# A change to a kernel

A Trainium2 kernel in raw Bass. Each change is traced through the code before it is run; then its result is given, and at the end why.

## The inputs

The reference program's inputs, by name, type and shape:

~~~text
x: float32 [16, 128, 256]
ctx_1024: float32 [16, 128, 256]
g_xattn: float32 [2]
g_ffn: float32 [2]
L0_xattn_Wq: float32 [256, 256]
L0_xattn_bq: float32 [256]
L0_xattn_Wk: float32 [256, 256]
L0_xattn_bk: float32 [256]
L0_xattn_Wv: float32 [256, 256]
L0_xattn_bv: float32 [256]
L0_xattn_Wo: float32 [256, 256]
L0_xattn_bo: float32 [256]
L0_ffn_shared_w1: float32 [512, 256]
L0_ffn_shared_w2: float32 [256, 512]
L0_ffn_expert_w1: float32 [8, 512, 256]
L0_ffn_expert_w2: float32 [8, 256, 512]
L0_ffn_router_w: float32 [8, 256]
L0_ffn_ln_gamma: float32 [256]
L0_ffn_ln_beta: float32 [256]
L1_xattn_gamma_media: float32 [256]
L1_xattn_beta_media: float32 [256]
L1_xattn_gamma_lat: float32 [256]
L1_xattn_beta_lat: float32 [256]
L1_xattn_Wq: float32 [256, 1024]
L1_xattn_bq: float32 [1024]
L1_xattn_Wkv: float32 [256, 2048]
L1_xattn_bkv: float32 [2048]
L1_xattn_Wo: float32 [1024, 256]
L1_xattn_bo: float32 [256]
L1_ffn_proj_w: float32 [8, 256]
L1_ffn_proj_b: float32 [8]
L1_ffn_expert_bias: float32 [8]
L1_ffn_fc1_w: float32 [8, 512, 256]
L1_ffn_fc1_b: float32 [8, 512]
L1_ffn_fc2_w: float32 [8, 256, 512]
L1_ffn_fc2_b: float32 [8, 256]
L1_ffn_sh1_w: float32 [1024, 256]
L1_ffn_sh1_b: float32 [1024]
L1_ffn_sh2_w: float32 [256, 1024]
L1_ffn_sh2_b: float32 [256]
~~~

## The kernel

This version passes the check below. Parts that the changes do not touch are left out, as marked.

~~~python
from contextlib import ExitStack
import concourse.bass as bass
from concourse import mybir
F32 = mybir.dt.float32
F32R = mybir.dt.float32r
BF16 = mybir.dt.bfloat16
I32 = mybir.dt.int32
U32 = mybir.dt.uint32
ALU = mybir.AluOpType
ACT = mybir.ActivationFunctionType
AX = mybir.AxisListType
P = 128
LN_EPS = 1e-5
PARTS3 = ((0, 0), (0, 1), (1, 0))
def at_least(eng, sem, value):
# ... lines 16 to 31 stand in the diff
    def step(self, ins):
        ins.then_inc(self.sem, 1)
        self.n += 1
        self.eng.wait_ge(self.sem, self.base + self.n)
def norm_length(twice):
    return 15 + (twice > 0)
# ... lines 38 to 52 left out
        ins = dve.scalar_tensor_tensor(out=v[:, 0:twice], in0=a[:, 0:twice], scalar=LN_EPS, in1=v[:, 0:twice], op0=ALU.mult, op1=ALU.add)
# ... lines 54 to 64 left out
def norm_steps(dve, s, stats, mean, rstd, tmp, twice):
    for n in range(norm_length(twice)):
        s.step(norm_step(dve, n, stats, mean, rstd, tmp, twice))
def program(nc, A, out):
    NB, S, D = A["x"].shape
    assert S == P and D == 256
    KD = D // P
    ctx = ExitStack()
    def sb(name, shape, dt=F32, where=ctx, side="left"):
        return where.enter_context(nc.sbuf_tensor(name, shape, dt, side=side))
    def ps(name, shape, dt=F32, where=ctx):
        return where.enter_context(nc.psum_tensor(name, shape, dt))
    def sem(name, where=ctx):
        return where.enter_context(nc.semaphore(name))
    with ctx:
        x_sb = sb("x_sb", [P, NB, D])
        m1 = sorted_tokens(nc, A, NB, D)
        rows = sb("rows", [P, NB, m1["ROW"]])
        ctx_sb = rows[:, :, 0:D]
        ident = sb("ident", [P, P])
        gates = sb("gates", [P, 4])
        mean, rstd, stats = sb("mean", [P, 2 * NB]), sb("rstd", [P, 2 * NB]), sb("stats", [P, 2 * NB, 6])
        nt2 = [sb(f"norm_tmp{i}", [P, 2 * NB]) for i in range(3)]
        (x_mean, c_mean), (x_rstd, c_rstd) = ((t[:, 0:NB], t[:, NB:2 * NB]) for t in (mean, rstd))
        x_stats, c_stats = stats[:, 0:NB, :], stats[:, NB:2 * NB, :]
        nt = [t[:, 0:NB] for t in nt2]
# ... lines 91 to 97 stand in the diff
                      s1=sb("m0_s1", [P, NE + 1, KF], F32, early), s2=sb("m0_s2", [P, NE + 1, D], F32, early),
                      gamma=sb("m0_gamma", [P, KD], F32, early), beta=sb("m0_beta", [P, KD], F32, early),
                      router=sb("m0_router", [P, KD, NE], F32, early), zeros=sb("m0_zeros", [P, D], F32, early),
# ... lines 101 to 116 stand in the diff
    NH = 16
    HD = D // NH
    NG = 4
    NQK, NV = 3, 4
    NE, F = A["L0_ffn_expert_w1"].shape[:2]
    KF = F // P
    NHALF, NRAW = 2 * (NE + 1), 3
    w1t, w2t, s1, s2, ones, zeros, xg = (m0[n] for n in ("w1t", "w2t", "s1", "s2", "ones", "zeros", "xg"))
# ... lines 125 to 145 left out
        raw = [sb(f"t_raw{i}", [P, KF * D], F32, c) for i in range(NRAW)]
# ... lines 147 to 157 left out
        psX = ps("a0_psX", [P, 4, P], F32, c)
# ... lines 159 to 257 left out
                def step(t):
                    if due(t + 1):
                        below(t + 1)
                    if there(t + 3):
                        residual(t + 3)
# ... lines 263 to 309 left out
                def keep(h):
                    e, w, _ = half(h)
                    act.wait_ge(s["turned"], h + 1)
                    dst = w1t[:, e, :, :].rearrange("p k f -> p (k f)") if w == 0 else w2t[:, e, :, :].rearrange("p k f -> p (k f)")
                    act.activation(dst, psQ[:].rearrange("p a m t -> p (a m t)").bitcast(BF16), ACT.Copy).then_inc(s["kept"], 1)
# ... lines 315 to 385 left out
                def split(i):
                    dve.wait_ge(s["max_done"], 2 * i + 2)
                    if i == 0:
                        dve.wait_ge(s["zeroed"], 1)
                    at_least(dve, s["nmt_done"], i)
                    dve.tensor_copy(nmw[:, :, 0:NG], nmax[:]).then_inc(s["nm_hi"], 1)
                    dve.wait_ge(s["nm_hi"], i + 1)
                    dve.tensor_tensor(nmw[:, :, NG:2 * NG], nmax[:], nmw[:, :, 0:NG].bitcast(F32), ALU.subtract).then_inc(s["nm_done"], 1)
# ... lines 394 to 404 left out
                def statistics(i):
                    dve.wait_ge(s["x_done"], i + 1)
                    dve.bn_stats(x_stats[:, i, :], x_sb[:, i, :])
# ... lines 408 to 590 left out
def prefix_steps(dve, s, src, bufs, n):
    a, b = src, bufs[0]
    shift, turn = 1, 0
    while shift < n:
# ... lines 595 to 597 left out
        a, b = b, bufs[turn % 2]
# ... lines 599 to 605 stand in the diff
    NT = NB + NE
    SH = NE
    w1t, w2t, s1, s2, gamma, beta, router, ones, upper, xg = (
        m0[n] for n in ("w1t", "w2t", "s1", "s2", "gamma", "beta", "router", "ones", "upper", "xg"))
    yg = nc.dram_tensor("m0_expert_out", (NT * P, D), F32, kind="Internal").ap()
    n_sb = sb("m0_n", [P, NB, D], F32, over, "right")
    prob = sb("m0_prob", [P, NB], F32, over, "right")
    pos = sb("m0_pos", [P, NB], U32, over, "right")
    with ExitStack() as c:
# ... lines 615 to 632 stand in the diff
    with ExitStack() as c:
# ... lines 634 to 638 left out
        with nc.Block() as block:
            @block.vector
            def _(dve):
                k = Steps(dve, s["steps"])
# ... lines 643 to 650 left out
                def split(i, b):
                    dve.wait_ge(s["scaled"], i + 1)
                    k = Steps(dve, s["steps"], base + i)
                    k.step(dve.tensor_copy(hT[0][:, :, i, :], h[b][:]))
                    dve.tensor_tensor(hT[1][:, :, i, :], h[b][:], hT[0][:, :, i, :].bitcast(F32), ALU.subtract)\
                       .then_inc(s["split"], 1)
# ... lines 657 to 676 left out
            def _(pool):
                with pool.Fori(0, NB // 2) as i:
                    for b in range(2):
                        pool.wait_ge(s["normed"], i * 2 + b + 1)
                        pool.tensor_copy(n_sb[:, i * 2 + b, 0:D], n_t[b][:]).then_inc(s["kept"], 1)
# ... lines 682 to 710 left out
            def _(act):
                def scale(i, b, first=False):
# ... lines 713 to 722 left out
                    ins.then_inc(s["scaled"], 1)
                scale(0, 0, True)
                scale(1, 1, True)
# ... lines 726 to 732 stand in the diff
        shifted = sb("r0_shifted", [P, NB, NE], F32, c)
# ... lines 734 to 745 left out
        after = sb("r0_after", [P, NT, NE], F32, c)
# ... lines 747 to 749 left out
        s = {n: sem(f"r0_{n}", c) for n in "steps iota_done shifted_done exp_done hot_done ranked".split()}
        with nc.Block() as block:
# ... lines 752 to 757 stand in the diff
                act.activation(expd[:], shifted[:], ACT.Exp).then_inc(s["exp_done"], 1)
            @block.tensor
            def _(pe):
                pe.wait_ge(s["hot_done"], 1)
                flat = hot[:].rearrange("p b e -> p (b e)")
                pe.matmul(psR[:, 0, :], upper[:], flat, start=True, stop=True)
                pe.matmul(psR[:, 1, :], ones[:], flat, start=True, stop=True).then_inc(s["ranked"], 1)
            @block.vector
            def _(dve):
                k = Steps(dve, s["steps"])
# ... lines 768 to 798 left out
                k.step(dve.tensor_copy(pos[:], posf[:]))
                k.step(dve.tensor_tensor(after[:], iota[:].unsqueeze(2).to_broadcast([P, NT, NE]),
# ... lines 801 to 807 stand in the diff
        g = [sb(f"s0_g{i}", [P, KF, 2 * P], F32, c) for i in range(2)]
# ... lines 809 to 815 stand in the diff
                for i in range(NB):
                    pool.indirect_dma_start(xg, bass.IndirectOffsetOnAxis(ap=pos[:, i:i + 1], axis=0), n_sb[:, i, :], None)\
                        .then_inc(scattered, 16)
# ... lines 819 to 850 left out
            def _(act):
                def silu(i, b):
                    for q in range(NQ):
                        act.wait_ge(s["up"], i * NQ + q + 1)
                        at_least(act, s["g_lo"], (i - 2) * NQ + q + 1)
                        for j in range(2):
# ... lines 857 to 877 stand in the diff
                    at_least(dve, s["down"], (i - 1) * 2)
                    for q in range(NQ):
                        own = slice(2 * q, 2 * q + 2)
                        dve.wait_ge(s["silu"], i * NQ + q + 1)
                        dve.tensor_copy(gs[b][0][:, own, :], g[b][:, own, :]).then_inc(s["g_hi"], 1)
# ... lines 883 to 895 stand in the diff
        xin = [sb(f"e0_xin{i}", [P, D], F32, c) for i in range(NIN)]
        h = [sb(f"e0_h{i}", [P, KD, P], F32, c) for i in range(2)]
        hs = [[sb(f"e0_h{n}{i}", [P, KD, P], F32R, c) for n in ("hi", "lo")] for i in range(2)]
        u = [sb(f"e0_u{i}", [P, F], F32, c) for i in range(2)]
# ... lines 900 to 911 stand in the diff
        def steps(step):
# ... lines 913 to 916 left out
        with nc.Block() as block:
            @block.sync
            def _(sp):
# ... lines 920 to 928 left out
                def step(t):
                    if there(t - LAG_OUT):
                        store(t - LAG_OUT)
                    if there(t + NIN - 1):
                        load(t + NIN - 1)
# ... lines 934 to 939 stand in the diff
# ... lines 940 to 946 left out
                def up(j):
                    b = j % 2
                    e = pe.value_load(owner[0:1, j:j + 1], min_val=0, max_val=SH - 1)
                    pe.wait_ge(s["split"], j + 1)
                    at_least(pe, s["up_out"], j - 1)
                    for n, (a, part) in enumerate([(a, part) for a in range(KD) for part in range(2)]):
                        ins = pe.matmul(psH[b][:], hs[b][part][:, a, :], w1t[:, e, a, :], start=(n == 0), stop=(n == 2 * KD - 1))
                    ins.then_inc(s["up"], 1)
# ... lines 955 to 980 left out
            def _(act):
# ... lines 982 to 1002 left out
                def step(t):
                    if there(t):
                        scale(t)
                    if there(t - LAG_UP):
                        up_out(t - LAG_UP)
                    if there(t - LAG_TURN2):
                        silu(t - LAG_TURN2)
# ... lines 1010 to 1016 stand in the diff
                    at_least(dve, s["up"], j - 1)
                    k = Steps(dve, s["steps"], j)
                    k.step(dve.tensor_copy(hs[b][0][:], h[b][:]))
                    dve.tensor_tensor(hs[b][1][:], h[b][:], hs[b][0][:].bitcast(F32), ALU.subtract).then_inc(s["split"], 1)
# ... lines 1021 to 1024 left out
                    k = Steps(dve, s["steps2"], j)
                    k.step(dve.tensor_copy(gs[b][0][:], g[b][:]))
                    dve.tensor_tensor(gs[b][1][:], g[b][:], gs[b][0][:].bitcast(F32), ALU.subtract).then_inc(s["split2"], 1)
# ... lines 1028 to 1032 left out
                    dve.tensor_tensor(y[b][:], psY[b][:], s2[:, e, :], ALU.mult).then_inc(s["y_done"], 1)
                def step(t):
                    if there(t - LAG_OUT):
                        out(t - LAG_OUT)
                    if there(t - 1):
                        split(t - 1)
                    if there(t - LAG_TURN2 - 1):
                        split2(t - LAG_TURN2 - 1)
# ... lines 1041 to 1055 stand in the diff
    PAIRS = NB // 2
    scale = float(DH) ** -0.5
    with ExitStack() as c:
        wq, wk = ([w[:, n, :].rearrange("p (k n) -> p k n", k=KD) for n in range(2)] for w in (m["w1"], m["w2"]))
        nw = [sb(f"a1_nw{n}", [P, KD, NH, D], F32R, c) for n in ("hi", "lo")]
# ... lines 1061 to 1088 stand in the diff
                                         (bv[:], A["L1_xattn_bkv"][NI:2 * NI].rearrange("(h p) -> p h", p=P)),
# ... lines 1090 to 1094 left out
                            sp.dma_start(dst, src).then_inc(s["small_in"], 16)
                    sp.wait_ge(s["small_in"], 128)
                @block.tensor
# ... lines 1098 to 1118 stand in the diff
                        ins = pe.matmul(psB[:], bvw[:, h, :], rawo[:, h, :], start=(h == 0), stop=(h == NH - 1))
                    ins.then_inc(s["b_done"], 1)
# ... lines 1121 to 1185 stand in the diff
        kv = [sb(f"a1_kv{i}", [P, 2, D], F32, c) for i in range(2)]
        tok = [[sb(f"a1_tok{n}{i}", [P, 2, 2, D], F32R, c) for n in ("hi", "lo")] for i in range(2)]
        kvT = [[sb(f"a1_kvT{n}{i}", [P, KD, 2, 2, P], F32R, c) for n in ("hi", "lo")] for i in range(2)]
        q = [[sb(f"a1_q{n}{i}", [P, 2, P], F32R, c) for n in ("hi", "lo")] for i in range(2)]
        k_ = [[sb(f"a1_k{n}{i}", [P, 2, 2 * P], F32R, c) for n in ("hi", "lo")] for i in range(2)]
        probs = [sb(f"a1_probs{i}", [P, 2, 2 * P], F32, c) for i in range(2)]
        pT = [[sb(f"a1_pT{n}{i}", [P, 2, 2, 2, P], F32R, c) for n in ("hi", "lo")] for i in range(2)]
        u = [[sb(f"a1_u{n}{i}", [P, KD, 2 * P], F32R, c) for n in ("hi", "lo")] for i in range(2)]
# ... lines 1194 to 1198 left out
        psU = [ps(f"a1_psU{i}", [P, KD, 2 * P], F32, c) for i in range(2)]
# ... lines 1200 to 1206 stand in the diff
        UNITS = NU + LAG_Y
# ... lines 1208 to 1212 left out
            return 2 + sum(coming(m, TURN_AT) is not None for m in range(min(n, NU)))
# ... lines 1214 to 1221 stand in the diff
                                     (m["proj"][:], A["proj_T"].rearrange("(k p) e -> p k e", p=P)),
# ... lines 1223 to 1227 left out
                for e in range(NE):
# ... lines 1229 to 1233 left out
                    sp.dma_start(rows[:, 0:D].rearrange("(t p) d -> p t d", p=P), zeros[:].unsqueeze(1).to_broadcast([P, TP, D]))\
# ... lines 1235 to 1240 stand in the diff
            def _(pe):
# ... lines 1242 to 1327 left out
            def _(act):
# ... lines 1329 to 1357 left out
                def weigh(ch):
                    act.wait_ge(s["u_done"], ch + 1)
                    at_least(act, s["y_done"], ch - 1)
                    act.activation(u[ch % 2][0][:], psU[ch % 2][:], ACT.Copy).then_inc(s["u_hi"], 1)
# ... lines 1362 to 1368 stand in the diff
                for n in range(UNITS):
# ... lines 1370 to 1382 left out
                    if 0 <= n - NU - 1 < 2:
# ... lines 1384 to 1389 stand in the diff
                                   pattern=[[1, P]], channel_multiplier=-1).then_inc(s["m1_const"], 1)
# ... lines 1391 to 1403 left out
            def _(dve):
                def norm(b):
# ... lines 1406 to 1411 stand in the diff
                    ins.then_inc(s["centred"], 1)
# ... lines 1413 to 1455 left out
                def statistics(pair):
                    dve.wait_ge(s["x_done"], pair + 1)
                    for b in (2 * pair, 2 * pair + 1):
                        ins = dve.bn_stats(x_stats[:, b, :], x_sb[:, b, :])
                    ins.then_inc(s["stats_done"], 1)
# ... lines 1461 to 1467 stand in the diff
                    if n == 0:
                        dve.wait_ge(s["stats_done"], PAIRS - 1)
# ... lines 1470 to 1479 left out
                for n in range(UNITS):
# ... lines 1481 to 1495 left out
                        turn(n - LAG_T)
# ... lines 1497 to 1502 stand in the diff
                    if n in (NU, NU + 1, NU + 2):
# ... lines 1504 to 1509 left out
def sorted_tokens(nc, A, NB, D):
    NE = A["fc1_T"].shape[0]
    NTOK, ROW = NB * P, D + 16
    CAP = -(-(-(-NTOK * 2 // NE) * 5) // 4)
    NSLOT = NE * CAP
    return dict(NE=NE, CAP=CAP, ROW=ROW, xg=nc.dram_tensor("m1_sorted", (NSLOT + 2 * NTOK, ROW), F32, kind="Internal").ap(),
                yg=nc.dram_tensor("m1_results", (2 * NTOK + NSLOT, D), F32, kind="Internal").ap())
def feed_forward_1(nc, A, sb, ps, sem, NB, D, KD, x_sb, ident, gates, x_stats, x_mean, x_rstd, nt, m1, m, out):
    NE, CAP, ROW, xg, yg = (m1[n] for n in ("NE", "CAP", "ROW", "xg", "yg"))
    F, KS = A["fc1_T"].shape[2], A["sh1_T"].shape[1] // P
    NTOK, NSLOT = NB * P, NE * CAP
    PAIRS, NQ, KF, NT, HALF = NB // 2, KS // 2, F // P, CAP // P, CAP // 2
    NC, NG, NY, NI = 2 * KF, 4, 4, 4
    assert CAP % P == 0 and HALF <= 512 and KD * F == KF * D and NQ == NG
    rows_sb, b2s, ones, upper, b1, proj, pb, eb = (m[n] for n in ("rows", "b2s", "ones", "upper", "b1", "proj", "pb", "eb"))
    with ExitStack() as c:
        turned = sb("m1_turned", [P, 2 * KD * NB * P], F32R, c)
        hT = [turned[:, n * KD * NB * P:(n + 1) * KD * NB * P].rearrange("p (k b t) -> p k b t", k=KD, b=NB) for n in range(2)]
        w1 = [m["w1"][:, n, :].rearrange("p (k f) -> p k f", k=KD) for n in range(2)]
        w2 = [m["w2"][:, n, :].rearrange("p (k d) -> p k d", k=KS) for n in range(2)]
# ... lines 1530 to 1552 left out
        results = sb("f1_results", [P, NB, D], F32, c)
        index = [sb(f"f1_index{i}", [P, NT], U32, c) for i in range(NI)]
        psH = [ps(f"f1_psH{i}", [P, 4 * P], F32, c) for i in range(NQ)]
        psY = [ps(f"f1_psY{i}", [P, 2, D], F32, c) for i in range(2)]
        psX = [ps(f"f1_psX{i}", [P, 4 * P], F32, c) for i in range(2)]
# ... lines 1558 to 1560 left out
        marks, tot, pre0, pre1, rank, hots, own = (sb(f"r1_{n}", [P, 2, NB, NE], F32, c)
                                                   for n in "marks tot pre0 pre1 rank hots own".split())
        kept, least = sb("r1_kept", [P, NB, NE], F32, c), sb("r1_least", [P, NB, NE], F32, c)
        ws, wk = sb("r1_ws", [P, 2, NB], F32, c), sb("r1_wk", [P, 2, NB], F32, c)
# ... lines 1565 to 1569 left out
        at, has, lost = (sb(f"r1_{n}", [P, 2, NB], F32, c) for n in "at has lost".split())
# ... lines 1571 to 1579 left out
        bits_of = lambda r: bits[:, r, :].unsqueeze(2).to_broadcast([P, CANDS, NE])
# ... lines 1581 to 1588 stand in the diff
                 "indexed x_biased combined out_done").split()
        s = {n: sem(f"f1_{n}", c) for n in names}
        w1_in, w2_in, x_in = ([sem(f"f1_{n}_in{i}", c) for i in range(2)] for n in ("w1", "w2", "x"))
        y_out = [sem(f"f1_y_out{i}", c) for i in range(NY)]
        scattered = [[sem(f"f1_scattered{n}{h}", c) for h in range(2)] for n in range(2)]
        GROUPS = 4
        gathered = [[sem(f"f1_gathered{n}{j}", c) for j in range(GROUPS)] for n in range(2)]
        PG = NB // GROUPS
        xg_t = xg[0:NSLOT].rearrange("(e t p) d -> e p t d", p=P, t=NT)
        yg_b = yg[0:2 * NTOK].rearrange("(n b p) d -> n p b d", p=P, n=2)
        flat = lambda t: t[:].rearrange("p a n -> p (a n)")
# ... lines 1600 to 1615 left out
        with nc.Block() as block:
# ... lines 1617 to 1669 left out
            def _(pe):
# ... lines 1671 to 1678 stand in the diff
                        t = 2 * q + j
# ... lines 1680 to 1714 left out
                turn_row(1)
# ... lines 1716 to 1727 stand in the diff
                            up(i + 1, q)
# ... lines 1729 to 1906 left out
                k = Steps(dve, s["steps"])
                def split(i, q):
                    dve.wait_ge(s["g_hi"], i * NQ + q + 1)
                    dve.tensor_tensor(gs[i % 2][1][:, 2 * q:2 * q + 2, :], g[q % 2], gs[i % 2][0][:, 2 * q:2 * q + 2, :].bitcast(F32),
                                      ALU.subtract).then_inc(s["g_lo"], 1)
                def keep(i, j):
                    n = 2 * i + j
                    dve.wait_ge(s["down"], n + 1)
                    dve.scalar_tensor_tensor(out=x_sb[:, n, :], in0=psY[j][:, 0, :], scalar=gates[:, 3:4], in1=x_sb[:, n, :],
                                             op0=ALU.mult, op1=ALU.add).then_inc(s["kept"], 1)
# ... lines 1917 to 1920 left out
                    dve.tensor_tensor(hT[1][:, :, i, :], psN(i), hT[0][:, :, i, :].bitcast(F32), ALU.subtract).then_inc(s["h_lo"], 1)
# ... lines 1922 to 2049 left out
                    dve.tensor_tensor(y[n % NY][:], psY[n % 2][:, 0, :], xb2[:, e, :], ALU.add).then_inc(s["y_done"], 1)
# ... lines 2051 to 2113 left out
    A = {k[3:]: nc.dram_tensor(k, v.shape, mybir.dt.from_np(v.dtype), kind="ExternalInput").ap() for k, v in arrays.items()}
# ... lines 2115 to 2117 left out
~~~

## The check

Each version is built for the chip and then run in the instruction-level simulator with its race detector on. The run must end, and the outputs must be finite and agree with the reference within bounds. A version can fail by a data race, a semaphore race, a deadlock, NaN or inf, wrong values, a read of memory that it has not written, or a refusal by the build. The simulator fills memory that was never written with NaN and refuses most reads of bytes that still belong to an earlier tile. The race detector takes semaphore waits and drains, with what follows from them, as order. Queue order serves between TensorE's matmuls and transposes, except in the row-tile case below; on another engine it does not order a compute instruction's write after an earlier compute instruction's read, whatever the distance. It also counts as data races, when nothing orders them, two engines on one PSUM bank and 32-partition quadrant, reads included; two matmuls from different row tiles of one tiling mode into one bank and quadrant; and two Pool instructions in which different Q7 cores both read or both write the same 16 partitions, the cores being counted from each operand's start partition. A wait on an engine's compute instruction covers its earlier compute instructions. Most reads of SBUF or PSUM bytes last written under another tensor's name are refused, padding included.

## Change 1, to the kernel above

~~~diff
--- before.py
+++ after.py
@@ -16,16 +16,14 @@
     if isinstance(value, int) and value <= 0:
         return
     eng.wait_ge(sem, value)
-def recycle(nc):
-    used = sorted(x for x in nc.released_uncleared_semaphores)
-    with nc.Block() as block:
-        @block.gpsimd
-        def _(pool):
-            start = 0
-            for n in range(1, len(used) + 1):
-                if n == len(used) or used[n] != used[n - 1] + 1:
-                    pool.sem_clear(range(used[start], used[n - 1] + 1))
-                    start = n
+def recycle(nc, pool, cleared):
+    used = sorted(set(nc.released_uncleared_semaphores) - cleared)
+    cleared.update(used)
+    start = 0
+    for n in range(1, len(used) + 1):
+        if n == len(used) or used[n] != used[n - 1] + 1:
+            pool.sem_clear(range(used[start], used[n - 1] + 1))
+            start = n
 class Steps:
     def __init__(self, eng, sem, base=0):
         self.eng, self.sem, self.base, self.n = eng, sem, base, 0
@@ -91,7 +89,8 @@
         g = dict(nc=nc, A=A, sb=sb, ps=ps, sem=sem, NB=NB, D=D, KD=KD, x_sb=x_sb, ctx_sb=ctx_sb, ident=ident,
                  gates=gates, x_mean=x_mean, x_rstd=x_rstd, c_mean=c_mean, c_rstd=c_rstd,
                  x_stats=x_stats, c_stats=c_stats, nt=nt)
-        with ExitStack() as over, ExitStack() as early:
+        cleared = set()
+        with ExitStack() as over, ExitStack() as ahead, ExitStack() as early:
             NE, F, _ = A["L0_ffn_expert_w1"].shape
             KF = F // P
             m0 = dict(w1t=sb("m0_w1t", [P, NE + 1, KD, F], F32R, early), w2t=sb("m0_w2t", [P, NE + 1, KF, D], F32R, early),
@@ -101,16 +100,14 @@
                       ones=sb("m0_ones", [P, P], F32, early), upper=sb("m0_upper", [P, P], F32, early),
                       xg=nc.dram_tensor("m0_sorted", ((NB + NE) * P, D), F32, kind="Internal").ap())
             attention_0(**g, m0=m0)
-            recycle(nc)
-            begun = mixture_0(**g, over=over, m0=m0, both=(stats[:], mean[:], rstd[:], [t[:] for t in nt2]))
+            begun = mixture_0(**g, over=over, ahead=ahead, cleared=cleared, m0=m0, both=(stats[:], mean[:], rstd[:], [t[:] for t in nt2]))
             early.close()
             KS, NE1 = A["sh1_T"].shape[1] // P, m1["NE"]
             assert A["L1_xattn_Wq"].shape[1] == KS * P
             m = dict(rows=rows, w1=sb("a1_wq", [P, 2, KD * KS * P], F32R), w2=sb("a1_wk", [P, 2, KS * D], F32R),
                      b2s=sb("m1_b2s", [P, D]), ones=sb("m1_ones", [P, P]), upper=sb("m1_upper", [P, P]), b1=sb("m1_bs1", [P, KS]),
                      pb=sb("m1_pb", [P, NE1]), eb=sb("m1_eb", [P, NE1]), proj=sb("m1_proj", [P, KD, NE1]))
-            attention_1(**g, over=over, begun=begun, m1=m1, m=m)
-        recycle(nc)
+            attention_1(**g, ahead=ahead, cleared=cleared, begun=begun, m1=m1, m=m)
         feed_forward_1(nc, A, sb, ps, sem, NB, D, KD, x_sb, ident, gates, x_stats, x_mean, x_rstd, nt, m1, m, out)
 def attention_0(nc, A, sb, ps, sem, NB, D, KD, x_sb, ctx_sb, ident, gates, x_mean, x_rstd, c_mean, c_rstd,
                 x_stats, c_stats, nt, m0):
@@ -599,7 +596,7 @@
         shift *= 2
     return a
 def mixture_0(nc, A, sb, ps, sem, NB, D, KD, x_sb, ctx_sb, ident, gates, x_mean, x_rstd, c_mean, c_rstd,
-              x_stats, c_stats, nt, over, m0, both):
+              x_stats, c_stats, nt, over, ahead, cleared, m0, both):
     NE = A["L0_ffn_expert_w1"].shape[0]
     F = A["L0_ffn_expert_w1"].shape[1]
     KF = F // P
@@ -615,18 +612,18 @@
         logits = sb("m0_logits", [P, NB, NE], F32, c)
         owner = sb("m0_owner", [P, NT], I32, c)
         scattered = sem("m0_scattered")
-        sh = sb("m0_shared", [P, NB, D], F32, c)
         with ExitStack() as turned:
             hT = [sb(f"m0_hT{n}", [P, KD, NB, P], F32R, turned) for n in ("hi", "lo")]
             token_norms(nc, sb, ps, sem, NB, D, KD, x_sb, ident, x_mean, x_rstd, both, n_sb, hT,
                         logits, router, gamma, beta, NE, "m0", NB)
-            route_top1(nc, sb, ps, sem, NB, NE, NT, D, logits, prob, pos, owner, ones, upper, gates)
-            shared_ternary(nc, sb, ps, sem, NB, D, KD, KF, SH, hT, w1t, w2t, s1, sh, n_sb, pos, xg, scattered)
-        weights = dict(q=sb("a1_rawq", [P, KD, A["L1_xattn_Wq"].shape[1]], F32, over, "right"),
-                       kv=sb("a1_rawkv", [P, KD, A["L1_xattn_Wkv"].shape[1]], F32, over, "right"))
-        loaded = {n: sem(f"a1w_{n}_in", over) for n in weights}
-        expert_tiles(nc, sb, ps, sem, NB, NT, D, KD, KF, SH, x_sb, sh, s2, s1, w1t, w2t, gamma, beta, ident, owner,
-                     xg, yg, gates, scattered, A, weights, loaded)
+            route_top1(nc, sb, ps, sem, NB, NE, NT, D, logits, prob, pos, owner, ones, upper, gates, cleared)
+            shared_ternary(nc, sb, ps, sem, NB, D, KD, KF, SH, hT, w1t, w2t, s1, s2, gates, x_sb, n_sb, pos, xg, scattered)
+        weights = dict(q=sb("a1_rawq", [P, KD, A["L1_xattn_Wq"].shape[1]], F32, ahead, "right"),
+                       kv=sb("a1_rawkv", [P, KD, A["L1_xattn_Wkv"].shape[1]], F32, ahead, "right"),
+                       o=sb("a1_rawo", [P, A["L1_xattn_Wo"].shape[0] // P, D], F32, ahead, "right"))
+        loaded = {n: sem(f"a1w_{n}_in", ahead) for n in weights}
+        expert_tiles(nc, sb, ps, sem, NB, NT, D, KD, KF, SH, s2, s1, w1t, w2t, gamma, beta, ident, owner,
+                     xg, yg, scattered, A, weights, loaded)
     return dict(n_sb=n_sb, prob=prob, pos=pos, yg=yg, weights=weights, loaded=loaded)
 def token_norms(nc, sb, ps, sem, NB, D, KD, x_sb, ident, x_mean, x_rstd, norms, n_sb, hT,
                 logits, router, gamma, beta, NE, tag, twice):
@@ -726,7 +723,7 @@
                 with act.Fori(1, NB // 2) as i:
                     for b in range(2):
                         scale(i * 2 + b, b)
-def route_top1(nc, sb, ps, sem, NB, NE, NT, D, logits, prob, pos, owner, ones, upper, gates):
+def route_top1(nc, sb, ps, sem, NB, NE, NT, D, logits, prob, pos, owner, ones, upper, gates, cleared):
     with ExitStack() as c:
         best = sb("r0_best", [P, NB, 8], F32, c)
         index = sb("r0_index", [P, NB, 8], U32, c)
@@ -752,6 +749,7 @@
             @block.gpsimd
             def _(pool):
                 pool.iota(iota_i[:], pattern=[[1, NT]], base=0, channel_multiplier=0).then_inc(s["iota_done"], 1)
+                recycle(nc, pool, cleared)
             @block.scalar
             def _(act):
                 act.wait_ge(s["shifted_done"], 1)
@@ -801,7 +799,7 @@
                                          end[:].unsqueeze(1).to_broadcast([P, NT, NE]), ALU.is_ge))
                 k.step(dve.tensor_reduce(nown[:], after[:], AX.X, ALU.add))
                 k.step(dve.tensor_scalar(owner[:], nown[:], float(NE - 1), None, ALU.min))
-def shared_ternary(nc, sb, ps, sem, NB, D, KD, KF, SH, hT, w1t, w2t, s1, sh, n_sb, pos, xg, scattered):
+def shared_ternary(nc, sb, ps, sem, NB, D, KD, KF, SH, hT, w1t, w2t, s1, s2, gates, x_sb, n_sb, pos, xg, scattered):
     with ExitStack() as c:
         NQ = KF // 2
         PAIRS = NB // 2
@@ -809,7 +807,9 @@
         gs = [[sb(f"s0_g{n}{i}", [P, KF, 2 * P], F32R, c) for n in ("hi", "lo")] for i in range(2)]
         psH = [[ps(f"s0_psH{i}{q}", [P, 2, 2 * P], F32, c) for q in range(NQ)] for i in range(2)]
         psY = [ps(f"s0_psY{i}", [P, D], F32, c) for i in range(2)]
-        s = {n: sem(f"s0_{n}", c) for n in "up silu g_hi g_lo down kept".split()}
+        s2g = sb("s0_s2g", [P, D], F32, c)
+        y = [sb(f"s0_y{j}", [P, D], F32, c) for j in range(2)]
+        s = {n: sem(f"s0_{n}", c) for n in "up silu g_hi g_lo down kept s2g added".split()}
         with nc.Block() as block:
             @block.gpsimd
             def _(pool):
@@ -857,21 +857,11 @@
                             t = 2 * q + j
                             ins = act.activation(g[b][:, t, :], psH[b][q][:, j, :], ACT.Silu, scale=s1[:, SH, t:t + 1])
                         ins.then_inc(s["silu"], 1)
-                def keep(i):
-                    for j in range(2):
-                        act.wait_ge(s["down"], i * 2 + j + 1)
-                        act.activation(sh[:, i * 2 + j, :], psY[j][:], ACT.Copy).then_inc(s["kept"], 1)
                 silu(0, 0)
                 silu(1, 1)
-                for b in range(2):
-                    keep(b)
-                    silu(b + 2, b)
-                with act.Fori(1, PAIRS // 2 - 1) as i:
+                with act.Fori(1, PAIRS // 2) as i:
                     for b in range(2):
-                        keep(i * 2 + b)
-                        silu(i * 2 + b + 2, b)
-                for b in range(2):
-                    keep(PAIRS - 2 + b)
+                        silu(i * 2 + b, b)
             @block.vector
             def _(dve):
                 def split(i, b):
@@ -883,13 +873,25 @@
                         dve.wait_ge(s["g_hi"], i * NQ + q + 1)
                         dve.tensor_tensor(gs[b][1][:, own, :], g[b][:, own, :], gs[b][0][:, own, :].bitcast(F32), ALU.subtract)\
                            .then_inc(s["g_lo"], 1)
-                for i in range(4):
-                    split(i, i % 2)
-                with dve.Fori(2, PAIRS // 2) as i:
-                    for b in range(2):
-                        split(i * 2 + b, b)
-def expert_tiles(nc, sb, ps, sem, NB, NT, D, KD, KF, SH, x_sb, sh, s2, s1, w1t, w2t, gamma, beta, ident, owner,
-                 xg, yg, gates, scattered, A, weights, loaded):
+                def keep(i):
+                    for j in range(2):
+                        n = 2 * i + j
+                        dve.wait_ge(s["down"], n + 1)
+                        at_least(dve, s["added"], n - 1)
+                        dve.tensor_tensor(y[j][:], psY[j][:], s2g[:], ALU.mult).then_inc(s["kept"], 1)
+                    for j in range(2):
+                        n = 2 * i + j
+                        dve.wait_ge(s["kept"], n + 1)
+                        dve.tensor_tensor(x_sb[:, n, :], x_sb[:, n, :], y[j][:], ALU.add).then_inc(s["added"], 1)
+                dve.tensor_scalar(s2g[:], s2[:, SH, :], gates[:, 2:3], None, ALU.mult).then_inc(s["s2g"], 1)
+                dve.wait_ge(s["s2g"], 1)
+                for i in range(PAIRS + 1):
+                    if i < PAIRS:
+                        split(i, i % 2)
+                    if i > 0:
+                        keep(i - 1)
+def expert_tiles(nc, sb, ps, sem, NB, NT, D, KD, KF, SH, s2, s1, w1t, w2t, gamma, beta, ident, owner,
+                 xg, yg, scattered, A, weights, loaded):
     F = KF * P
     with ExitStack() as c:
         NIN = 4
@@ -900,12 +902,11 @@
         g = [sb(f"e0_g{i}", [P, KF, P], F32, c) for i in range(2)]
         gs = [[sb(f"e0_g{n}{i}", [P, KF, P], F32R, c) for n in ("hi", "lo")] for i in range(2)]
         y = [sb(f"e0_y{i}", [P, D], F32, c) for i in range(2)]
-        s2g = sb("e0_s2g", [P, D], F32, c)
         psA = [ps(f"e0_psA{i}", [P, KD, P], F32, c) for i in range(2)]
         psH = [ps(f"e0_psH{i}", [P, F], F32, c) for i in range(2)]
         psT = [ps(f"e0_psT{i}", [P, KF, P], F32, c) for i in range(2)]
         psY = [ps(f"e0_psY{i}", [P, D], F32, c) for i in range(2)]
-        names = "turned scaled steps steps2 split up up_out turned2 silu split2 down y_done out0 out1 shared_in s2g".split()
+        names = "turned scaled steps steps2 split up up_out turned2 silu split2 down y_done out0 out1".split()
         s = {n: sem(f"e0_{n}", c) for n in names}
         x_in, y_out = [sem(f"e0_in{i}", c) for i in range(NIN)], [s["out0"], s["out1"]]
         LAG_UP, LAG_TURN2, LAG_DOWN, LAG_OUT = 2, 4, 6, 7
@@ -934,6 +935,7 @@
                     if t == 8:
                         sp.dma_start(weights["kv"][:], A["L1_xattn_Wkv"].rearrange("(k p) n -> p k n", p=P)).then_inc(loaded["kv"], 16)
                         sp.dma_start(weights["q"][:], A["L1_xattn_Wq"].rearrange("(k p) n -> p k n", p=P)).then_inc(loaded["q"], 16)
+                        sp.dma_start(weights["o"][:], A["L1_xattn_Wo"].rearrange("(h p) n -> p h n", p=P)).then_inc(loaded["o"], 16)
                 steps(step)
             @block.tensor
             def _(pe):
@@ -1010,7 +1012,6 @@
                 steps(step)
             @block.vector
             def _(dve):
-                dve.tensor_scalar(s2g[:], s2[:, SH, :], gates[:, 2:3], None, ALU.mult).then_inc(s["s2g"], 1)
                 def split(j):
                     b = j % 2
                     dve.wait_ge(s["scaled"], j + 1)
@@ -1041,15 +1042,10 @@
                 steps(step)
             @block.gpsimd
             def _(pool):
-                pool.wait_ge(s["s2g"], 1)
-                with pool.Fori(0, NB) as i:
-                    pool.tensor_tensor(sh[:, i, :], sh[:, i, :], s2g[:], ALU.mult).then_inc(s["shared_in"], 1)
-                    pool.wait_ge(s["shared_in"], i * 2 + 1)
-                    pool.tensor_tensor(x_sb[:, i, :], x_sb[:, i, :], sh[:, i, :], ALU.add).then_inc(s["shared_in"], 1)
                 for b in range(2):
                     pool.wait_ge(y_out[b], NT // 2 * 16)
 def attention_1(nc, A, sb, ps, sem, NB, D, KD, x_sb, ctx_sb, ident, gates, x_mean, x_rstd, c_mean, c_rstd,
-                x_stats, c_stats, nt, over, begun, m1, m):
+                x_stats, c_stats, nt, ahead, cleared, begun, m1, m):
     DH = 128
     NI = A["L1_xattn_Wq"].shape[1]
     NH = NI // DH
@@ -1061,28 +1057,30 @@
         bq, bk = sb("a1_bq", [P, NH], F32, c), sb("a1_bk", [P, NH], F32, c)
         bo = sb("a1_bo", [P, D], F32, c)
         gam, bet = sb("a1_gam", [P, 2, D], F32, c), sb("a1_bet", [P, 2, D], F32, c)
+        results, prob, pos, made = (begun[n] for n in ("n_sb", "prob", "pos", "yg"))
+        gathered = [sem(f"e0_gathered{i}") for i in range(NB)]
+        READY = 4
+        def gather(pool, i):
+            pool.indirect_dma_start(results[:, i, :], None, made, bass.IndirectOffsetOnAxis(ap=pos[:, i:i + 1], axis=0)).then_inc(gathered[i], 16)
+        def combine(dve, i, combined):
+            dve.wait_ge(gathered[i], 16)
+            dve.scalar_tensor_tensor(out=x_sb[:, i, :], in0=results[:, i, :], scalar=prob[:, i:i + 1],
+                                     in1=x_sb[:, i, :], op0=ALU.mult, op1=ALU.add).then_inc(combined, 1)
         with ExitStack() as r:
-            rawq, rawkv = begun["weights"]["q"], begun["weights"]["kv"]
-            n_sb, prob, pos, yg = (begun[n] for n in ("n_sb", "prob", "pos", "yg"))
-            gathered = [sem(f"e0_gathered{i}") for i in range(NB)]
-            rawo = sb("a1_rawo", [P, NH, D], F32, r)
-            wo = [sb(f"a1_wo{n}", [P, NH, D], F32R, r) for n in ("hi", "lo")]
-            vT = [sb(f"a1_vT{n}", [P, NH, D], F32R, r) for n in ("hi", "lo")]
+            rawq, rawkv, rawo = (begun["weights"][n] for n in ("q", "kv", "o"))
+            vT = sb("a1_vT", [P, NH, D], F32, r)
             bv = sb("a1_bv", [P, NH], F32, r)
             bvw = sb("a1_bvw", [P, NH, P], F32, r)
             psW = [ps(f"a1_psW{i}", [P, 2, D], F32, r) for i in range(2)]
             psN = [ps(f"a1_psN{i}", [P, KD, D], F32, r) for i in range(3)]
             psB = ps("a1_psB", [P, D], F32, r)
-            names = ("o_in small_in scaled q_hi k_hi o_hi o_lo steps combined bv_wide v_turned v_hi v_lo n_done n_hi n_lo "
-                     "b_done b_sum").split()
+            names = "small_in q_hi k_hi steps combined stats_done bv_wide v_turned v_done n_done n_hi n_lo b_done b_sum".split()
             s = {n: sem(f"a1w_{n}", r) for n in names}
-            q_in, kv_in = begun["loaded"]["q"], begun["loaded"]["kv"]
+            q_in, kv_in, o_in = (begun["loaded"][n] for n in ("q", "kv", "o"))
             flat = lambda t: t.rearrange("p a n -> p (a n)")
-            two = lambda t, j: t[:, 2 * j:2 * j + 2, :]
             with nc.Block() as block:
                 @block.sync
                 def _(sp):
-                    sp.dma_start(rawo[:], A["L1_xattn_Wo"].rearrange("(h p) n -> p h n", p=P)).then_inc(s["o_in"], 16)
                     with nc.allow_non_contiguous_dma(reason="a few hundred small parameters"):
                         for dst, src in ((bq[:], A["L1_xattn_bq"].rearrange("(h p) -> p h", p=P)),
                                          (bk[:], A["L1_xattn_bkv"][0:NI].rearrange("(h p) -> p h", p=P)),
@@ -1098,21 +1096,19 @@
                 def _(pe):
                     pe.wait_ge(kv_in, 16)
                     for j in range(NH // 2):
-                        at_least(pe, s["v_lo"], j - 1)
+                        at_least(pe, s["v_done"], j - 1)
                         for t in range(2):
                             for a in range(KD):
                                 cols = slice(NI + (2 * j + t) * DH, NI + (2 * j + t + 1) * DH)
                                 ins = pe.transpose(psW[j % 2][:, t, a * P:(a + 1) * P], rawkv[:, a, cols], ident[:])
                         ins.then_inc(s["v_turned"], 1)
-                    pe.wait_ge(s["o_lo"], 1)
+                    pe.wait_ge(o_in, 16)
                     for h in range(NH):
                         if h % 2 == 0:
-                            pe.wait_ge(s["v_lo"], h // 2 + 1)
+                            pe.wait_ge(s["v_done"], h // 2 + 1)
                         at_least(pe, s["n_lo"], h - 2)
                         for a in range(KD):
-                            for n, (x, y) in enumerate(PARTS3):
-                                ins = pe.matmul(psN[h % 3][:, a, :], vT[x][:, h, a * P:(a + 1) * P], wo[y][:, h, :],
-                                                start=(n == 0), stop=(n == 2))
+                            ins = pe.matmul(psN[h % 3][:, a, :], vT[:, h, a * P:(a + 1) * P], rawo[:, h, :], start=True, stop=True)
                         ins.then_inc(s["n_done"], 1)
                     pe.wait_ge(s["bv_wide"], 1)
                     for h in range(NH):
@@ -1121,65 +1117,54 @@
                 @block.scalar
                 def _(act):
                     act.wait_ge(q_in, 16)
-                    act.activation(rawq[:], rawq[:], ACT.Copy, scale=scale).then_inc(s["scaled"], 1)
-                    act.wait_ge(s["scaled"], 1)
-                    act.activation(flat(wq[0][:]), flat(rawq[:]), ACT.Copy).then_inc(s["q_hi"], 1)
+                    act.activation(flat(wq[0]), flat(rawq[:]), ACT.Copy, scale=scale).then_inc(s["q_hi"], 1)
                     for j in range(NH // 2):
                         act.wait_ge(s["v_turned"], j + 1)
-                        act.activation(two(vT[0], j), psW[j % 2][:], ACT.Copy).then_inc(s["v_hi"], 1)
-                    act.wait_ge(s["o_in"], 16)
-                    act.activation(flat(wo[0][:]), flat(rawo[:]), ACT.Copy).then_inc(s["o_hi"], 1)
+                        act.activation(vT[:, 2 * j:2 * j + 2, :], psW[j % 2][:], ACT.Copy).then_inc(s["v_done"], 1)
                     act.wait_ge(kv_in, 16)
-                    act.activation(wk[0][:], rawkv[:, :, 0:NI], ACT.Copy).then_inc(s["k_hi"], 1)
+                    act.activation(wk[0], rawkv[:, :, 0:NI], ACT.Copy).then_inc(s["k_hi"], 1)
                     for h in range(NH):
                         act.wait_ge(s["n_done"], h + 1)
                         act.activation(nw[0][:, :, h, :], psN[h % 3][:], ACT.Copy).then_inc(s["n_hi"], 1)
                 @block.gpsimd
                 def _(pool):
-                    for i in range(NB):
-                        pool.indirect_dma_start(n_sb[:, i, :], None, yg, bass.IndirectOffsetOnAxis(ap=pos[:, i:i + 1], axis=0))\
-                            .then_inc(gathered[i], 16)
+                    for i in range(READY):
+                        gather(pool, i)
                     pool.wait_ge(s["small_in"], 128)
                     pool.tensor_copy(bvw[:], bv[:].unsqueeze(2).to_broadcast([P, NH, P])).then_inc(s["bv_wide"], 1)
                 @block.vector
                 def _(dve):
-                    def combine(i):
-                        dve.wait_ge(gathered[i], 16)
-                        dve.scalar_tensor_tensor(out=x_sb[:, i, :], in0=n_sb[:, i, :], scalar=prob[:, i:i + 1],
-                                                 in1=x_sb[:, i, :], op0=ALU.mult, op1=ALU.add).then_inc(s["combined"], 1)
-                    def statistics(i):
-                        dve.wait_ge(s["combined"], i + 1)
-                        return dve.bn_stats(x_stats[:, i, :], x_sb[:, i, :])
                     def product(h):
                         dve.wait_ge(s["n_hi"], h + 1)
                         dve.tensor_tensor(nw[1][:, :, h, :], psN[h % 3][:], nw[0][:, :, h, :].bitcast(F32), ALU.subtract)\
                            .then_inc(s["n_lo"], 1)
                     k = Steps(dve, s["steps"])
                     dve.wait_ge(s["q_hi"], 1)
-                    dve.tensor_tensor(flat(wq[1][:]), flat(rawq[:]), flat(wq[0][:]).bitcast(F32), ALU.subtract)
-                    for j in range(NH // 2):
-                        dve.wait_ge(s["v_hi"], j + 1)
-                        dve.tensor_tensor(two(vT[1], j), psW[j % 2][:], two(vT[0], j).bitcast(F32), ALU.subtract).then_inc(s["v_lo"], 1)
-                    dve.wait_ge(s["o_hi"], 1)
-                    dve.tensor_tensor(flat(wo[1][:]), flat(rawo[:]), flat(wo[0][:]).bitcast(F32), ALU.subtract).then_inc(s["o_lo"], 1)
+                    dve.scalar_tensor_tensor(out=flat(wq[1]), in0=flat(rawq[:]), scalar=scale, in1=flat(wq[0]).bitcast(F32),
+                                             op0=ALU.mult, op1=ALU.subtract)
                     dve.wait_ge(s["k_hi"], 1)
-                    dve.tensor_tensor(wk[1][:], rawkv[:, :, 0:NI], wk[0][:].bitcast(F32), ALU.subtract)
-                    for i in range(NB):
-                        combine(i)
-                        if i > 0:
-                            statistics(i - 1)
-                        if i % 2 == 1:
-                            product(i // 2)
-                    k.step(statistics(NB - 1))
-                    norm_steps(dve, k, x_stats, x_mean, x_rstd, nt, NB)
+                    dve.tensor_tensor(wk[1], rawkv[:, :, 0:NI], wk[0].bitcast(F32), ALU.subtract)
+                    for i in range(READY):
+                        combine(dve, i, s["combined"])
+                    for i in range(READY):
+                        dve.wait_ge(s["combined"], i + 1)
+                        ins = dve.bn_stats(x_stats[:, i, :], x_sb[:, i, :])
+                    ins.then_inc(s["stats_done"], 1)
+                    product(0)
+                    dve.wait_ge(s["stats_done"], 1)
+                    ready = (x_stats[:, 0:READY, :], x_mean[:, 0:READY], x_rstd[:, 0:READY], [t[:, 0:READY] for t in nt], 0)
+                    for n in range(norm_length(0)):
+                        k.step(norm_step(dve, n, *ready))
+                        if n % 2 == 1 and n // 2 + 1 < NH:
+                            product(n // 2 + 1)
                     dve.wait_ge(s["small_in"], 128)
                     dve.tensor_scalar(bq[:], bq[:], scale, None, ALU.mult)
                     dve.wait_ge(s["b_done"], 1)
                     dve.tensor_tensor(bo[:], psB[:], bo[:], ALU.add).then_inc(s["b_sum"], 1)
                     dve.wait_ge(s["b_sum"], 1)
                     dve.tensor_scalar(bo[:], bo[:], gates[:, 1:2], None, ALU.mult)
-        over.close()
-        raw = [sb("d_raw1", [P, KD * A["sh1_T"].shape[1]], F32, c), sb("d_raw2", [P, A["sh2_T"].shape[0] // P * D], F32, c)]
+        ahead.close()
+        raw = [results[:].rearrange("p b d -> p (b d)")[:, n * KD * NI:(n + 1) * KD * NI] for n in range(2)]
         NE, CAP, ROW, xg, yg = (m1[n] for n in ("NE", "CAP", "ROW", "xg", "yg"))
         zeros, spare = sb("a1_zeros", [P, D], F32, c), sb("a1_spare", [P, NE * CAP // P, ROW - D], I32, c)
         centred = sb("a1_centred", [P, 2, D], F32, c)
@@ -1200,7 +1185,7 @@
         psY = ps("a1_psY", [P, 2, D], F32, c)
         names = ("centred normed resid kv_turned kv_hi kv_lo tok_hi tok_lo k_done k_hi k_lo q_done q_hi q_lo s_done max_done "
                  "exp_done rsum_done p_done t_done pt_hi pt_lo u_done u_hi u_lo y_done x_done const_done zeroed w1_in w2_in w_hi "
-                 "m1_in m1_const stats_done chain").split()
+                 "m1_in m1_const stats_done chain combined entered links").split()
         s = {n: sem(f"a1_{n}", c) for n in names}
         LAG_S, LAG_T, LAG_U, LAG_Y = 1, 2, 4, 5
         NCH = NU
@@ -1214,8 +1199,6 @@
         with nc.Block() as block:
             @block.sync
             def _(sp):
-                sp.dma_start(raw[0][:].rearrange("p (k f) -> p k f", k=KD), A["sh1_T"].rearrange("(k p) f -> p k f", p=P)).then_inc(s["w1_in"], 16)
-                sp.dma_start(raw[1][:].rearrange("p (k d) -> p k d", d=D), A["sh2_T"].rearrange("(k p) d -> p k d", p=P)).then_inc(s["w2_in"], 16)
                 with nc.allow_non_contiguous_dma(reason="a few hundred small parameters"):
                     for dst, src in ((m["b1"][:], A["L1_ffn_sh1_b"].rearrange("(k p) -> p k", p=P)),
                                      (m["b2s"][:], A["L1_ffn_sh2_b"].partition_broadcast(P)),
@@ -1235,6 +1218,9 @@
                       .then_inc(s["zeroed"], 16)
                     sp.dma_start(yg[e * RT * P:(e + 1) * RT * P].rearrange("(t p) d -> p t d", p=P),
                                  zeros[:].unsqueeze(1).to_broadcast([P, RT, D])).then_inc(s["zeroed"], 16)
+                sp.wait_ge(s["combined"], NB - READY)
+                sp.dma_start(raw[0].rearrange("p (k f) -> p k f", k=KD), A["sh1_T"].rearrange("(k p) f -> p k f", p=P)).then_inc(s["w1_in"], 16)
+                sp.dma_start(raw[1].rearrange("p (k d) -> p k d", d=D), A["sh2_T"].rearrange("(k p) d -> p k d", p=P)).then_inc(s["w2_in"], 16)
                 sp.wait_ge(s["zeroed"], NE * 48)
                 sp.wait_ge(s["m1_in"], 80)
             @block.tensor
@@ -1362,7 +1348,7 @@
                 def round_weights(w):
                     act.wait_ge(s["w1_in" if w == 0 else "w2_in"], 16)
                     act.wait_ge(s["q_done"], NU)
-                    act.activation(m["w1" if w == 0 else "w2"][:, 0, :], raw[w][:], ACT.Copy).then_inc(s["w_hi"], 1)
+                    act.activation(m["w1" if w == 0 else "w2"][:, 0, :], raw[w], ACT.Copy).then_inc(s["w_hi"], 1)
                 for b in range(2):
                     stage_kv(b)
                     stage_tokens(b)
@@ -1384,6 +1370,9 @@
                         round_weights(n - NU - 1)
             @block.gpsimd
             def _(pool):
+                for i in range(READY, NB):
+                    gather(pool, i)
+                recycle(nc, pool, cleared)
                 pool.memset(m["ones"][:], 1.0).then_inc(s["m1_const"], 1)
                 pool.wait_ge(s["m1_const"], 1)
                 pool.affine_select(out=m["upper"][:], in_=m["ones"][:], compare_op=ALU.is_gt, fill=0.0, base=0,
@@ -1406,6 +1395,8 @@
                     at_least(dve, s["kv_turned"], b - 1)
                     at_least(dve, s["tok_lo"], b - 1)
                     at_least(dve, s["normed"], b)
+                    if b >= READY:
+                        dve.wait_ge(s["links"], norm_length(0))
                     for m, (src, mean) in enumerate(((ctx_sb, c_mean), (x_sb, x_mean))):
                         ins = dve.scalar_tensor_tensor(out=centred[:, m, :], in0=src[:, b, :], scalar=mean[:, b:b + 1],
                                                        in1=gam[:, m, :], op0=ALU.subtract, op1=ALU.mult)
@@ -1461,7 +1452,19 @@
                 def lower_weights(w):
                     dve.wait_ge(s["w_hi"], w + 1)
                     own = m["w1" if w == 0 else "w2"]
-                    dve.tensor_tensor(own[:, 1, :], raw[w][:], own[:, 0, :].bitcast(F32), ALU.subtract)
+                    dve.tensor_tensor(own[:, 1, :], raw[w], own[:, 0, :].bitcast(F32), ALU.subtract)
+                rest = slice(READY, NB)
+                entry = (x_stats[:, rest, :], x_mean[:, rest], x_rstd[:, rest], [t[:, rest] for t in nt], 0)
+                def enter(b):
+                    combine(dve, b, s["combined"])
+                    dve.wait_ge(s["combined"], b - READY + 1)
+                    dve.bn_stats(x_stats[:, b, :], x_sb[:, b, :]).then_inc(s["entered"], 1)
+                def entry_link(n):
+                    if n == 0:
+                        dve.wait_ge(s["entered"], NB - READY)
+                    else:
+                        dve.wait_ge(s["links"], n)
+                    norm_step(dve, n, *entry).then_inc(s["links"], 1)
                 DONE = NB - 2
                 before = (x_stats[:, 0:DONE, :], x_mean[:, 0:DONE], x_rstd[:, 0:DONE], [t[:, 0:DONE] for t in nt], 0)
                 def chain(n):
@@ -1497,6 +1500,12 @@
                     if n >= NH + LAG_Y - 1 and (n - LAG_Y + 1) % NH == 0:
                         residual((n - LAG_Y + 1) // NH - 1)
                         statistics((n - LAG_Y + 1) // NH - 1)
+                    if n < 4:
+                        for b in range(READY + 3 * n, READY + 3 * n + 3):
+                            enter(b)
+                    elif n < 7:
+                        for step in range((n - 4) * 5, min((n - 3) * 5, norm_length(0))):
+                            entry_link(step)
                     if n in (NU - 3, NU - 2, NU - 1):
                         for step in range((n - NU + 3) * 5, min((n - NU + 4) * 5, norm_length(0))):
                             chain(step)
@@ -1581,8 +1590,8 @@
         psL = psY[0][:, 1, 0:NB * NE].rearrange("p (b e) -> p b e", e=NE)
         psC = psX[0][:, 0:CANDS * NE].rearrange("p (c e) -> p c e", e=NE)
         psR = psX[1][:].rearrange("p (n m b e) -> p n m b e", n=2, m=2, e=NE)
-        LAST, SLOTS = NB - 2, 4
-        banks = (psX[0][:, 0:D], psX[1][:, 0:D], psY[1][:, 0, :], psH[NQ - 1][:, 0:D])
+        LAST, SLOTS = NB - 2, 3
+        banks = (psX[0][:, 0:D], psX[1][:, 0:D], psY[1][:, 0, :])
         psN = lambda i: banks[i % SLOTS].rearrange("p (a t) -> p a t", a=KD)
         names = ("row_done n_turned h_done h_hi h_lo scored up gelu g_hi g_lo down kept steps iota_done bits_done biased sigmoid counted count_out marked ranked "
                  "placed tagged b_in turned xt_hi xt_lo w1_hi w1_lo w2_hi w2_lo xup xgelu xg_hi xg_lo xdown y_done "
@@ -1671,8 +1680,6 @@
                 def up(i, q):
                     if q == 0:
                         pe.wait_ge(s["h_lo"], 2 * i + 2)
-                    if (i, q) == (0, NQ - 1):
-                        pe.wait_ge(s["h_lo"], NB)
                     at_least(pe, s["gelu"], (i - 1) * NQ + q + 1)
                     tiles = slice(2 * i, 2 * i + 2)
                     for j in range(2):
@@ -1716,12 +1723,10 @@
                 for i in range(2, NB):
                     turn_row(i)
                     score(i - 2)
-                    if i in (9, 13):
-                        up(0, (i - 9) // 4)
+                    if i in (3, 6, 9, 12):
+                        up(0, i // 3 - 1)
                 score(NB - 2)
                 score(NB - 1)
-                for q in range(2, NQ):
-                    up(0, q)
                 for i in range(PAIRS):
                     for q in range(NQ):
                         if i + 1 < PAIRS:
~~~

### Trace

1. Hunks in order.
- `recycle` loses its own Block and takes `pool` and a `cleared` set.
- A new stack `ahead` is added, and the two standalone `recycle` calls go.
- `m0_shared` goes. The raw weights, with `o` added, live in `ahead`, on the right.
- `route_top1` and attention 1's Pool stream now call `recycle`.
- `shared_ternary` gains `s2g`, `y`, and the semaphores `s2g` and `added`. Its `keep` moves from ScalarE to VectorE and updates `x_sb`.
- `expert_tiles` drops the Pool update.
- Attention 1 gathers only `READY = 4` rows in its first block and 12 in the second. `vT` becomes plain fp32, and the `psN` products read `rawo` itself in place of `wo`.
- `raw` becomes a view of `m0_n`.
- The semaphores `combined`, `entered` and `links` are new in the second block.
- In the last layer, `SLOTS` goes from 4 to 3, a PE wait goes, and the `up(0, q)` calls move earlier.

2. `recycle` in the route block. Could it clear a semaphore in use? It reads `nc.released_uncleared_semaphores`. The `r0_*` names are open in `c`, and `m0_scattered` is open in the outer stack, so neither is released. Those of attention 0 and of the norms belong to finished Blocks, which is the boundary that the old clear used as well. Numbers cleared here and later reused fall out of the second clear through `- cleared`. That can cost free numbers; how the allocator hands them out is not printed. The second call comes after Pool's gathers, and `gathered[i]` is still open, so it is not touched.

3. Stacks. On the right, `over` holds `m0_n`, `m0_prob` and `m0_pos`. `ahead` lies above them with q 8 KiB, kv 16 KiB and o 8 KiB. `ahead.close()` comes first and `over` ends after attention 1, so the order is last in, first out. In the expert block 8 KiB is added and the 16 KiB of `m0_shared` is gone. In the second attention block the 16 KiB of `m0_n` replaces the two `d_raw` tensors of 8 KiB each, and `prob` and `pos` add 64 bytes each before padding.

4. `shared_ternary`, ScalarE. With NB = 16, PAIRS is 8. `silu(0)` and `silu(1)` run, then `Fori(1, 4)` gives 2 to 7, eight in all. `silu(i)` waits for `g_lo >= (i-2)*NQ+q+1`, which frees `g[b]`. Removing `keep` from this engine removes no wait that `silu` needs.

5. VectorE there. i=0: `split(0)`. i=1: `split(1)`, `keep(0)`. i=8: `keep(7)`.
- Does `split(i)` before `keep(i-1)` form a cycle? `split(i)` waits for `down >= 2(i-1)`, that is, the tiles up to pair i-2.
- Those tiles need `psY` freed by `keep(i-3)`, which is earlier in the VectorE stream. `split(7)` needs `down >= 12`, and `keep(5)` has run before it. The PE loop itself is left out.
- `kept` still rises once per tile, in tile order, as before.

6. `y[j]` and `x_sb`. Tile n waits `added >= n-1`, so tile n-2's add has read `y[j]`. The add waits `kept >= n+1`. `s2g` has a completion wait before use. `psY` is one PSUM input with SBUF scalars beside it, which VectorE allows. Each `x_sb[:, n, :]` is updated once, so the result matches the removed Pool loop.

7. `rawo` is loaded at t == 8 with `loaded["o"]`, and PE waits `o_in` for 16 before the products. `vT` is written by ScalarE only. PE waits `v_done >= h//2+1`, and `psW[j%2]` is reused after `v_done >= j-1`, which is the read of j-2. Both operands are fp32, so the types agree. `psN[h%3]` is reused after `n_lo >= h-2`, which covers h-3.

8. `wq` low: VectorE waits `q_hi`, then computes `rawq*scale - hi`. The in-place scaling is gone, so `rawq` is intact for it. Both halves come from the same scaled value, up to one fp32 rounding.

9. First-block norms. Four combines are followed by four `bn_stats`, each behind its own wait, up to `combined >= 4`, the last incrementing `stats_done`. That wait covers the earlier ones. NH is 8: `product(0)` first, then n = 1, 3, ..., 13 give products 1 to 7. `norm_length(0)` is 15, so all eight run. ScalarE's `n_hi` and PE's slots do not wait for anything later in the chain.

10. Second block. n=0..3 enters rows 4-6, 7-9, 10-12, 13-15. Each waits `gathered[b]`, then `combined >= b-3`; row 15 waits for 12. `entered` reaches 12. At n=4, 5, 6 the links are 0-4, 5-9, 10-14, and link k waits `links >= k`. The end value is 15.

11. Could `norm(b)` for b = 4 be issued before n = 7, so that VectorE waits on itself? It waits `links >= 15`. Each pair takes NH = 8 units. If pair 1 is prepared in units 0 to 7, row 4 belongs to pair 2 and is prepared in units 8 to 15. The exact `coming` lines are left out, but staging one pair ahead fits after n = 6. This remains the riskiest schedule point.

12. Do the statistics columns collide? `statistics(0)` starts at n = 12 and writes columns 0 and 1, outside `rest`. `chain` reuses `nt` from n = NU-3, far beyond the fifteenth link. `norm` has waited on `links` by then, so those reads and writes are ordered. `residual(0)` also starts at n = 12, after every entry.

13. `raw` over `results`: 2 × 256 × 16 / 4 gives KD*NI = 2048 elements per half, and the two halves fill 4096 = NB*D. SP waits `combined >= 12` before writing. That means every second-block combine has read its row; rows 0-3 were read in the preceding block. Both DMAs write under the name `m0_n`, so the later reads are of that tensor. SP's earlier DMAs are issued before this wait, and VectorE's entries need only Pool's gathers, so no loop arises. In the entries `made` keeps the old `yg`, although `yg` is rebound.

14. Last layer. Rows use banks `psX[0]`, `psX[1]`, `psY[1]`; rows 12 to 15 fall on 0, 1, 2, 0. `psH[3]` is no longer a row bank, which is why `wait_ge(h_lo, NB)` could go. `up(0, q)` at i = 3, 6, 9, 12 gives q = 0..3. `up(0,0)` waits `h_lo >= 2`. By i = 3 rows 0 to 3 are turned; row 3 needs slot 0 free, and rows 0 and 1 need nothing later from PE. `psC` in `psX[0]` now follows row 15 rather than row 12. It is written for the counts, after all scores; the wait before it is left out, though the counts derive from VectorE work that would follow its row reads.

15. Weighing. No printed line shows an unordered access. The riskiest new access is the DMA into `raw` over the gathered rows, closed by `sp.wait_ge(s["combined"], NB - READY)`. The residual doubts are the unseen reuse of row banks, the placing of `norm(4)`, and semaphore numbers after the `cleared` set. The forecast is a pass.

Verdict before the run: it passes the check (chance of passing: 73 in 100).

### Result

The version passed the check.

## Why change 1 passed

A near version produced NaN or inf:

~~~text
NonfiniteError: m1_results has 32768 nan elements, 100% of the runs that the gather moves
~~~

From that version to this one (the hunks that bear on the fault; 10 others are left out):

~~~diff
--- before.py
+++ after.py
@@ -1056,9 +1058,9 @@
         bo = sb("a1_bo", [P, D], F32, c)
         gam, bet = sb("a1_gam", [P, 2, D], F32, c), sb("a1_bet", [P, 2, D], F32, c)
-        results, prob, pos, yg = (begun[n] for n in ("n_sb", "prob", "pos", "yg"))
+        results, prob, pos, made = (begun[n] for n in ("n_sb", "prob", "pos", "yg"))
         gathered = [sem(f"e0_gathered{i}") for i in range(NB)]
         READY = 4
         def gather(pool, i):
-            pool.indirect_dma_start(results[:, i, :], None, yg, bass.IndirectOffsetOnAxis(ap=pos[:, i:i + 1], axis=0)).then_inc(gathered[i], 16)
+            pool.indirect_dma_start(results[:, i, :], None, made, bass.IndirectOffsetOnAxis(ap=pos[:, i:i + 1], axis=0)).then_inc(gathered[i], 16)
         def combine(dve, i, combined):
             dve.wait_ge(gathered[i], 16)
~~~

The change splits the sixteen gathers: rows 0 to 3 in the first block, `for i in range(READY, NB)` in the second. Between them `attention_1` rebinds a name: `NE, CAP, ROW, xg, yg = (m1[n] ...)`. `gather` is a nested function, so Python looks up its names when it is called, not when it is defined. In the near version it names `yg`, so its first four calls read `m0_expert_out` and the twelve later ones read `m1_results`.

At that point `m1_results` holds no expert output, only zeros where `zeros` has already landed, and NaN elsewhere. The message names that tensor, and 32768 = 128 × 256 is one row block of one gather: every element it moves is NaN.

Here the source is bound as `results, prob, pos, made = ...` and `gather` passes `made`. Nothing in the printed lines rebinds `made`, so all sixteen calls read `m0_expert_out`. The old kernel had every gather run in the first block, before the rebinding; that order protected it. The rule comes from Python and the code; the message confirms the tensor.

The other new risk, loading `raw` over `m0_n`, is held by `sp.wait_ge(s["combined"], NB - READY)`: 12 counts, one for each late row.

The trace in hindsight. The forecast was right. Step 13 decided it: "`made` keeps the old `yg`, although `yg` is rebound". It came as an aside; step 15 ranked the DMA into `raw` as riskiest instead.

Step 6 is false in "one PSUM input with SBUF scalars beside it": `s2g[:]` is a `[P, D]` tensor input. One PSUM and one SBUF tensor is still legal.

Step 11 rested on left-out lines ("the exact `coming` lines are left out"), step 14 on an unseen wait before `psC`, step 5 on the unseen PE loop, step 2 on unprinted semaphore allocation. The pass settles these doubts for the simulator; chip not run. The counts of 12 entries, 15 links and 8 products hold.

To carry over. When a change moves calls of a nested helper later in a function, check every outer name the helper reads for a rebinding between the definition and the new call. Here an unpacking of `yg` would have changed the gather's source.
